# A change to a kernel

A Trainium2 kernel in Tile. Each change is traced through the code before it is run; then its result is given, and at the end why.

## The inputs

From the reference program:

~~~python
kernel_name = 'mk_decoder_preln_d2_seqx_r4_845cf4'
~~~

The reference program's inputs, by name, type and shape:

~~~text
x: float32 [8, 112, 512]
ctx_512: float32 [8, 375, 128]
L0_attn_Wq: float32 [512, 2048]
L0_attn_bq: float32 [2048]
L0_attn_Wk: float32 [512, 512]
L0_attn_bk: float32 [512]
L0_attn_Wv: float32 [512, 512]
L0_attn_bv: float32 [512]
L0_attn_Wo: float32 [2048, 512]
L0_attn_bo: float32 [512]
L0_attn_sinks: float32 [32]
L0_xattn_Wq: float32 [2048, 512]
L0_xattn_w_kc_q: float32 [16, 128, 384]
L0_xattn_w_kc_kv: float32 [16, 128, 128]
L0_xattn_W_qr: float32 [16, 384, 64]
L0_xattn_W_kr: float32 [16, 128, 64]
L0_xattn_Wo: float32 [512, 2048]
L0_ffn_w_fc: float32 [2048, 512]
L0_ffn_w_proj: float32 [512, 2048]
L1_attn_Wq: float32 [2048, 512]
L1_attn_Wk: float32 [512, 512]
L1_attn_Wv: float32 [512, 512]
L1_attn_Wo: float32 [512, 2048]
L1_xattn_Wq: float32 [512, 512]
L1_xattn_Wkv_expand: float32 [1024, 128]
L1_xattn_Wout: float32 [512, 512]
L1_ffn_Wg: float32 [2, 512, 8]
L1_ffn_bg: float32 [2, 8]
L1_ffn_Wup: float32 [6, 512, 256]
L1_ffn_bup: float32 [6, 256]
L1_ffn_Wsw: float32 [6, 256, 256]
L1_ffn_bsw: float32 [6, 256]
L1_ffn_Wdn: float32 [6, 256, 512]
L1_ffn_bdn: float32 [6, 512]
L1_ffn_Wsu: float32 [512, 512]
L1_ffn_bsu: float32 [512]
L1_ffn_Wsa: float32 [256, 256]
L1_ffn_bsa: float32 [256]
L1_ffn_Wsd: float32 [512, 512]
L1_ffn_bsd: float32 [512]
~~~

## The kernel

This version passes the check below.

~~~python
from contextlib import ExitStack
import numpy as np
import concourse.bass as bass
import concourse.tile as tile
from concourse import mybir
from concourse._compat import with_exitstack
F32 = mybir.dt.float32
AF = mybir.ActivationFunctionType
ALU = mybir.AluOpType
AX = mybir.AxisListType
P = 128
NB, T, D = 8, 112, 512
NC = D // P
HB = NB // 2
HT = HB * T
L, LC, NLC = 375, 125, 3
DCTX = 128
NEG = -1.0e30
G = 4
_CONSTS = {}
def _constants():
    f = np.float32
    def rope(layer, e, width):
        sign = np.where(np.arange(P) % width < width // 2, f(-1.0), f(1.0))[:, None]
        cos, sin, scale = np.cos(e).astype(f), np.sin(e).astype(f) * sign, f(width**-0.5)
        return {
            f"cosk{layer}": cos, f"sink{layer}": sin, f"cosq{layer}": cos * scale, f"sinq{layer}": sin * scale,
        }
    def freqs(n, dim):
        inv = (f(1.0) / f(10000.0) ** (np.arange(0, dim, 2, dtype=f) / f(dim))).astype(f)
        return np.arange(n, dtype=f)[:, None] * inv[None, :]
    def tall(a):
        out = np.zeros((P, a.shape[1]), f)
        out[: a.shape[0]] = a
        return out
    f0 = freqs(T, 64)
    e0 = np.concatenate([f0, f0], 1)
    e0 = np.concatenate([e0, e0], 1).T
    e1 = np.repeat(freqs(T, 128), 2, axis=1).T
    ek = np.repeat(freqs(L, DCTX), 2, axis=1)
    ck, sk = np.cos(ek).astype(f), np.sin(ek).astype(f)
    sk[:, : DCTX // 2] *= f(-1.0)
    def rows(a):
        return a.reshape(NLC, LC, DCTX).transpose(1, 0, 2).reshape(LC, NLC * DCTX)
    i, j = np.arange(T)[:, None], np.arange(T)[None, :]
    m0 = np.where((j > i) | (i - j >= 64), f(NEG), f(0.0)).astype(f)
    m1 = np.where(j > i, f(NEG), f(0.0)).astype(f)
    before = np.tile((np.arange(8)[None, :] < np.arange(8)[:, None]).astype(f).reshape(1, 64), (P, 1))
    parts = {
        "ident": np.eye(P, dtype=f),
        **rope(0, e0, 64),
        **rope(1, e1, 128),
        "mask0": tall(m0),
        "mask1": tall(m1),
        "before": before,
        "coskv": tall(rows(ck)),
        "sinkv": tall(rows(sk)),
        "ones": np.ones((P, P), f),
    }
    at, out = 0, []
    for name, a in parts.items():
        _CONSTS[name] = (at, a.shape[1])
        at += a.shape[1]
        out.append(a)
    return np.ascontiguousarray(np.concatenate(out, 1))
_COLS = {"bq": 16, "bk": 4, "bup": 12, "bsw": 12, "bsu": 4, "bsa": 2}
_ROWS = {"bv": 512, "bo": 512, "sinks": 32, "bg": 16}
def _spans(widths):
    at, out = 0, {}
    for k, n in widths.items():
        out[k] = (at, n)
        at += n
    return out, at
def _tiles(w):
    n = w.shape[0] // D
    return w.reshape(n, NC, P, D).transpose(0, 2, 1, 3).reshape(n, P, NC * D)
def _column_tiles(w):
    n = w.shape[1] // D
    return w.reshape(NC, P, n, D).transpose(2, 1, 0, 3).reshape(n, P, NC * D)
def _layout(a):
    out = {"x": a["x"], "ctx": a["ctx_512"], "consts": _constants()}
    wq = a["L0_attn_Wq"].reshape(D, 4, 2, 4, 64).transpose(0, 1, 3, 2, 4).reshape(D, 2048)
    bq = a["L0_attn_bq"].reshape(4, 2, 4, 64).transpose(0, 2, 1, 3).reshape(16, P)
    wo = a["L0_attn_Wo"].reshape(4, 2, 4, 64, D).transpose(0, 2, 1, 3, 4).reshape(2048, D)
    out["a_q"], out["a_o"] = _column_tiles(wq), _tiles(wo)
    out["a_kv"] = np.concatenate([_tiles(a["L0_attn_Wk"]), _tiles(a["L0_attn_Wv"])], 0)
    out["b_q"] = a["L0_xattn_Wq"].reshape(4, 4, P, D).transpose(0, 2, 1, 3).reshape(4, P, 4 * D)
    out["b_o"] = a["L0_xattn_Wo"].T.reshape(4, 4, P, D).transpose(0, 2, 1, 3).reshape(4, P, 4 * D)
    kcq = a["L0_xattn_w_kc_q"].reshape(4, 4, P, 3, P).transpose(0, 4, 1, 3, 2)
    out["b_kcq"] = kcq.reshape(4, P, 4 * 3 * P)
    qr = a["L0_xattn_W_qr"].reshape(4, 4, 3, P, 64).transpose(0, 3, 1, 2, 4)
    out["b_qr"] = qr.reshape(4, P, 4 * 3 * 64)
    kr = a["L0_xattn_W_kr"].reshape(4, 4, P, 64).transpose(0, 3, 1, 2)
    out["b_kr"] = kr.reshape(4, 64, 4 * P)
    kckv = a["L0_xattn_w_kc_kv"].reshape(4, 4, P, P).transpose(0, 2, 1, 3)
    out["b_kckv"] = kckv.reshape(4, P, 4 * P)
    out["c_w"] = np.concatenate([_column_tiles(a["L0_ffn_w_fc"].T), _tiles(a["L0_ffn_w_proj"].T)], 0)
    out["d_q"], out["d_o"] = _column_tiles(a["L1_attn_Wq"].T), _tiles(a["L1_attn_Wo"].T)
    out["d_kv"] = np.concatenate([_tiles(a["L1_attn_Wk"].T), _tiles(a["L1_attn_Wv"].T)], 0)
    out["e_qo"] = np.concatenate([_tiles(a["L1_xattn_Wq"].T), _tiles(a["L1_xattn_Wout"].T)], 0)
    out["e_kv"] = a["L1_xattn_Wkv_expand"].T
    up = a["L1_ffn_Wup"].reshape(3, 2, D, 256).transpose(0, 2, 1, 3).reshape(3, D, D)
    up = np.concatenate([up, a["L1_ffn_Wsu"][None]], 0)
    out["f_up"] = up.reshape(4, NC, P, D).transpose(0, 2, 1, 3).reshape(4, P, NC * D)
    dn = np.concatenate([a["L1_ffn_Wdn"].reshape(1536, D), a["L1_ffn_Wsd"]], 0)
    out["f_dn"] = _tiles(dn)
    sw = np.concatenate([a["L1_ffn_Wsw"], a["L1_ffn_Wsa"][None]], 0)
    out["f_sw"] = sw.reshape(7, 2, P, 256).transpose(2, 0, 1, 3).reshape(P, 14 * 256)
    out["f_g"] = a["L1_ffn_Wg"].reshape(2, NC, P, 8).transpose(2, 0, 1, 3).reshape(P, 64)
    out["f_bd"] = np.concatenate([a["L1_ffn_bdn"], a["L1_ffn_bsd"][None]], 0)
    cols = [bq, a["L0_attn_bk"], a["L1_ffn_bup"], a["L1_ffn_bsw"], a["L1_ffn_bsu"], a["L1_ffn_bsa"]]
    out["cols"] = np.concatenate([c.reshape(-1, P) for c in cols], 0).T
    rows = [a["L0_attn_bv"], a["L0_attn_bo"], a["L0_attn_sinks"], a["L1_ffn_bg"]]
    out["rows"] = np.concatenate([r.reshape(1, -1) for r in rows], 1)
    return {k: np.ascontiguousarray(v) for k, v in out.items()}
@with_exitstack
def decoder(ctx: ExitStack, tc: tile.TileContext, i: dict, out: bass.AP):
    nc = tc.nc
    cpool = ctx.enter_context(tc.tile_pool(name="cpool", bufs=1))
    wpool = ctx.enter_context(tc.tile_pool(name="wpool", bufs=8))
    xpool = ctx.enter_context(tc.tile_pool(name="xpool", bufs=2))
    spool = ctx.enter_context(tc.tile_pool(name="spool", bufs=4))
    x = cpool.tile([T, NB, D], F32, name="x")
    for b in range(NB):
        nc.sync.dma_start(out=x[:, b, :], in_=i["x"][b])
    consts = cpool.tile([P, i["consts"].shape[1]], F32, name="consts")
    nc.scalar.dma_start(out=consts, in_=i["consts"])
    def const(name, parts=P):
        at, n = _CONSTS[name]
        return consts[:parts, at : at + n]
    ident = const("ident")
    spans, n = _spans(_COLS)
    cols = cpool.tile([P, n], F32, name="cols")
    nc.scalar.dma_start(out=cols, in_=i["cols"])
    def col(name, k):
        return cols[:, spans[name][0] + k : spans[name][0] + k + 1]
    rspans, n = _spans(_ROWS)
    rows = cpool.tile([T, n], F32, name="rows")
    nc.scalar.dma_start(out=rows, in_=i["rows"].partition_broadcast(T))
    def row(name):
        return rows[:, rspans[name][0] : rspans[name][0] + rspans[name][1]]
    eps5 = cpool.tile([P, 1], F32, name="eps5")
    nc.vector.memset(eps5, 1e-5)
    eps6 = cpool.tile([P, 1], F32, name="eps6")
    nc.vector.memset(eps6, 1e-6)
    ctxT = cpool.tile([P, NB, T], F32, name="ctxT")
    def weight(src, name):
        t = wpool.tile([P, 4, D], F32, tag="w", name=name)
        nc.sync.dma_start(out=t.rearrange("p a b -> p (a b)"), in_=src)
        return t
    def mm(psum, name):
        return psum.tile([P, D], F32, tag="mm", name=name)
    def accumulate(ps, pairs):
        for k, (lhsT, rhs) in enumerate(pairs):
            nc.tensor.matmul(ps, lhsT, rhs, start=(k == 0), stop=(k == len(pairs) - 1))
    def bcols(b):
        return slice((b % HB) * T, (b % HB + 1) * T)
    def norm_scale(mv, eps, n, name):
        rstd = spool.tile([T, n], F32, tag="rstd", name=f"rstd_{name}")
        nc.scalar.activation(rstd, mv[:, :, 1], AF.Sqrt, bias=eps[:T])
        nc.vector.reciprocal(rstd, rstd)
        return rstd
    def layernorm(srcs, dsts, eps, name):
        n = len(srcs)
        mv = spool.tile([T, n, 2], F32, tag="mv", name=f"mv_{name}")
        for k, s in enumerate(srcs):
            st = spool.tile([T, 6], F32, tag="st", name=f"st_{name}_{k}")
            nc.vector.bn_stats(st, s)
            nc.vector.bn_aggr(mv[:, k, :], st)
        rstd = norm_scale(mv, eps, n, name)
        for k, (s, d) in enumerate(zip(srcs, dsts)):
            nc.vector.tensor_scalar(d, s, mv[:, k, 0:1], rstd[:, k : k + 1], ALU.subtract, ALU.mult)
    def transposed(psum, src, dst, name, tag="t"):
        pt = psum.tile([P, D], F32, tag=tag, name=f"pt_{name}")
        for c in range(NC):
            nc.tensor.transpose(pt[:, c * T : (c + 1) * T], src[:, c * P : (c + 1) * P], ident[:T, :T])
        nc.scalar.copy(dst, pt[:, :HT].rearrange("p (c t) -> p c t", c=NC))
    def normed_halves(pool, psum, name, tag="t"):
        halves = []
        for hf in range(2):
            xT = xpool.tile([P, NC, HT], F32, tag="xT", name=f"xT_{name}_{hf}")
            bs = range(hf * HB, (hf + 1) * HB)
            xn = [pool.tile([T, D], F32, tag="xn", name=f"xn_{name}_{b}") for b in bs]
            layernorm([x[:, b, :] for b in bs], xn, eps5, f"{name}_{hf}")
            for k, b in enumerate(bs):
                transposed(psum, xn[k], xT[:, :, bcols(b)], f"{name}_{b}", tag)
            halves.append(xT)
        return halves
    def softmax(pool, heads, n, scale, mask, sink, name):
        p = pool.tile([T, 4, n], F32, tag="p", name=f"p_{name}")
        nmax = spool.tile([T, 4], F32, tag="nmax", name=f"nmax_{name}")
        total = spool.tile([T, 4], F32, tag="total", name=f"total_{name}")
        if len(heads) == 1:
            ps = heads[0]
            if mask is not None:
                nc.vector.scalar_tensor_tensor(
                    p, ps, scale, mask.unsqueeze(1).to_broadcast([T, 4, n]), ALU.mult, ALU.add
                )
                src, scale = p, 1.0
            else:
                src = ps
            if sink is None:
                nc.vector.tensor_reduce(nmax, src, AX.X, ALU.max, negate=True)
            else:
                nc.vector.tensor_reduce(nmax, src, AX.X, ALU.max)
                nc.vector.tensor_tensor(nmax, nmax, sink, ALU.max)
                nc.vector.tensor_scalar(nmax, nmax, -1.0, None, ALU.mult)
            if scale != 1.0:
                nc.vector.tensor_scalar(nmax, nmax, scale, None, ALU.mult)
            for h in range(4):
                nc.scalar.activation(
                    p[:, h, :], src[:, h, :], AF.Exp, bias=nmax[:, h : h + 1], scale=scale,
                    accum_out=total[:, h : h + 1],
                )
        else:
            for h in range(4):
                ps = heads[h]()
                nc.vector.tensor_reduce(nmax[:, h : h + 1], ps, AX.X, ALU.max, negate=True)
                nc.scalar.activation(
                    p[:, h, :], ps, AF.Exp, bias=nmax[:, h : h + 1], scale=1.0, accum_out=total[:, h : h + 1]
                )
        if sink is not None:
            es = spool.tile([T, 4], F32, tag="es", name=f"es_{name}")
            nc.vector.tensor_tensor(es, sink, nmax, ALU.add)
            nc.scalar.activation(es, es, AF.Exp)
            nc.vector.tensor_tensor(total, total, es, ALU.add)
        nc.vector.reciprocal(total, total)
        nc.gpsimd.tensor_tensor(p, p, total.unsqueeze(2).to_broadcast([T, 4, n]), ALU.mult)
        return p
    def probs_transposed(pool, psum, p, name):
        pt = psum.tile([P, D], F32, tag="t", name=f"ppt_{name}")
        for h in range(4):
            nc.tensor.transpose(pt[:T, h * T : (h + 1) * T], p[:, h, :], ident[:T, :T])
        pT = pool.tile([T, 4 * T], F32, tag="pT", name=f"pT_{name}")
        nc.vector.tensor_copy(pT, pt[:T, : 4 * T])
        return pT
    def project_out(psum, b, pairs, name):
        ps = mm(psum, f"po_{name}_{b}")
        accumulate(ps[:T, :], pairs)
        nc.vector.tensor_tensor(x[:, b, :], x[:, b, :], ps[:T, :], ALU.add)
    def self_attention(layer, psum):
        l0 = layer == 0
        key = "ad"[layer]
        width = 64 if l0 else 128
        half = width // 2
        with tc.tile_pool(name=f"at{layer}", bufs=2, reuse_waits="tile") as pool:
            wk = weight(i[f"{key}_kv"][0], f"wk{layer}")
            wv = weight(i[f"{key}_kv"][1], f"wv{layer}")
            xT = normed_halves(pool, psum, f"at{layer}", "mm")
            v = pool.tile([T, NB, D], F32, tag="v", bufs=1, name=f"v{layer}")
            for b in range(NB):
                ps = mm(psum, f"pv{layer}_{b}")
                accumulate(ps[:T, :], [(xT[b // HB][:, c, bcols(b)], wv[:, c, :]) for c in range(NC)])
                if l0:
                    nc.vector.tensor_tensor(v[:, b, :], ps[:T, :], row("bv"), ALU.add)
                    nc.gpsimd.tensor_tensor(x[:, b, :], x[:, b, :], row("bo"), ALU.add)
                else:
                    nc.vector.tensor_copy(v[:, b, :], ps[:T, :])
            def roped(dst, w, at, xh, bias, which, name):
                cos, sin = (
                    const(f"{n}{which}{layer}").unsqueeze(1).to_broadcast([P, HB, T]) for n in ("cos", "sin")
                )
                ps = mm(psum, f"pr_{name}")
                accumulate(ps[:, :HT], [(w[:, c, at : at + P], xh[:, c, :]) for c in range(NC)])
                raw = pool.tile([P, HT], F32, tag="raw", bufs=3, name=f"raw_{name}")
                if bias is None:
                    nc.scalar.copy(raw, ps[:, :HT])
                else:
                    nc.scalar.activation(raw, ps[:, :HT], AF.Identity, bias=bias)
                turned = pool.tile([P, HT], F32, tag="turned", bufs=3, name=f"turned_{name}")
                for at in range(0, P, half):
                    other = at ^ half
                    nc.sync.dma_start(out=turned[at : at + half, :], in_=raw[other : other + half, :])
                by_batch = lambda t: t.rearrange("p (b t) -> p b t", b=HB)
                nc.gpsimd.tensor_tensor(by_batch(dst), by_batch(raw), cos, ALU.mult)
                nc.vector.tensor_tensor(by_batch(turned), by_batch(turned), sin, ALU.mult)
                nc.gpsimd.tensor_tensor(dst, dst, turned, ALU.add)
            def attend(g, units, qT, kT, oT, nm):
                ps = psum.tile([P, 8, P], F32, tag="s", bufs=1, name=f"ps_{nm}")
                for h in range(4):
                    for u, (b, s) in enumerate(units):
                        at = slice(s * width, (s + 1) * width)
                        nc.tensor.matmul(
                            ps[:T, 4 * u + h, :T], qT[at, h, bcols(b)], kT[at, bcols(b)], start=True, stop=True
                        )
                n = T + 1 if l0 else T
                p = pool.tile([T, 8, n], F32, tag="p", name=f"p_{nm}")
                src = ps[:T, :, :T]
                if l0:
                    nc.gpsimd.tensor_copy(p[:, :, T], row("sinks")[:, 8 * g : 8 * g + 8])
                    nc.vector.tensor_tensor(
                        p[:, :, :T], src, const("mask0", T).unsqueeze(1).to_broadcast([T, 8, T]), ALU.add
                    )
                    src = p
                nmax = spool.tile([T, 8], F32, tag="nmax", name=f"nmax_{nm}")
                nc.vector.tensor_reduce(nmax, src, AX.X, ALU.max, negate=True)
                total = spool.tile([T, 8], F32, tag="total", name=f"total_{nm}")
                for h in range(8):
                    nc.scalar.activation(
                        p[:, h, :], src[:, h, :], AF.Exp, bias=nmax[:, h : h + 1], accum_out=total[:, h : h + 1]
                    )
                nc.vector.reciprocal(total, total)
                nc.gpsimd.tensor_tensor(
                    p[:, :, :T], p[:, :, :T], total.unsqueeze(2).to_broadcast([T, 8, T]), ALU.mult
                )
                pt = psum.tile([P, 8, P], F32, tag="t", bufs=1, name=f"ppt_{nm}")
                for h in range(8):
                    nc.tensor.transpose(pt[:T, h, :T], p[:, h, :T], ident[:T, :T])
                pT = pool.tile([T, 8, T], F32, tag="pT", name=f"pT_{nm}")
                nc.vector.tensor_copy(pT, pt[:T, :, :T])
                banks = 1 if l0 else 2
                po = psum.tile([P, banks, D], F32, tag="o", bufs=2 // banks, name=f"po_{nm}")
                for u, (b, s) in enumerate(units):
                    at, kv = slice(s * width, (s + 1) * width), g * (P // width) + s
                    nc.tensor.matmul(
                        po[at, 0 if l0 else u, :HT], v[:, b, kv * width : (kv + 1) * width],
                        pT[:, 4 * u : 4 * u + 4, :].rearrange("p h q -> p (h q)"), start=True, stop=True,
                    )
                for u, b in enumerate(sorted({b for b, _ in units})):
                    nc.scalar.copy(oT[:, :, bcols(b)], po[:, u, :HT].rearrange("p (h q) -> p h q", h=4))
            for g in range(G):
                wq = weight(i[f"{key}_q"][g], f"wq{layer}_{g}")
                wo = weight(i[f"{key}_o"][g], f"wo{layer}_{g}")
                if g % 2 == 0:
                    wos, oTs = [], []
                wos.append(wo)
                for hf in range(2):
                    nm = f"{layer}_{g}_{hf}"
                    kT = pool.tile([P, HT], F32, tag="kT", name=f"kT_{nm}")
                    roped(kT, wk, g * P, xT[hf], col("bk", g) if l0 else None, "k", f"k_{nm}")
                    qT = pool.tile([P, 4, HT], F32, tag="qT", name=f"qT_{nm}")
                    for c in range(4):
                        roped(qT[:, c, :], wq, c * P, xT[hf], col("bq", 4 * g + c) if l0 else None, "q", f"q_{nm}_{c}")
                    if g % 2 == 0:
                        oTs.append(pool.tile([P, 8, HT], F32, tag="oT", name=f"oT_{nm}"))
                    oT = oTs[hf]
                    bs = list(range(hf * HB, (hf + 1) * HB))
                    units = [[(b, 0), (b, 1)] for b in bs] if l0 else [[(b, 0), (b + 1, 0)] for b in bs[::2]]
                    for k, unit in enumerate(units):
                        attend(g, unit, qT, kT, oT[:, 4 * (g % 2) : 4 * (g % 2) + 4, :], f"{nm}_{k}")
                    if g % 2:
                        for b in bs:
                            project_out(
                                psum, b, [(oT[:, c, bcols(b)], wos[c // 4][:, c % 4, :]) for c in range(8)], nm
                            )
    def folded_weights(pool, psum, g):
        wq = weight(i["b_q"][g], f"bq_{g}")
        woT = weight(i["b_o"][g], f"bo_{g}")
        kcq = pool.tile([P, 4, 3, P], F32, tag="kcq", bufs=1, name=f"kcq_{g}")
        nc.sync.dma_start(out=kcq.rearrange("p a b c -> p (a b c)"), in_=i["b_kcq"][g])
        qr = pool.tile([P, 4, 3, 64], F32, tag="qr", bufs=1, name=f"qr_{g}")
        nc.sync.dma_start(out=qr.rearrange("p a b c -> p (a b c)"), in_=i["b_qr"][g])
        kr = pool.tile([64, 4, P], F32, tag="kr", bufs=1, name=f"kr_{g}")
        nc.sync.dma_start(out=kr.rearrange("p a b -> p (a b)"), in_=i["b_kr"][g])
        kckv = pool.tile([P, 4, P], F32, tag="kckv", bufs=1, name=f"kckv_{g}")
        nc.sync.dma_start(out=kckv.rearrange("p a b -> p (a b)"), in_=i["b_kckv"][g])
        ps = mm(psum, f"pB_{g}")
        for h in range(4):
            accumulate(ps[:64, h * P : (h + 1) * P], [(qr[:, h, c, :], kcq[:, h, c, :]) for c in range(3)])
        rk = pool.tile([64, 4, P], F32, tag="rk", bufs=1, name=f"rk_{g}")
        nc.vector.tensor_copy(rk.rearrange("p a b -> p (a b)"), ps[:64, :])
        ps = mm(psum, f"pA_{g}")
        for h in range(4):
            nc.tensor.matmul(ps[:, h * P : (h + 1) * P], rk[:, h, :], kr[:, h, :], start=True, stop=True)
        kd = pool.tile([P, 4, P], F32, tag="kd", bufs=1, name=f"kd_{g}")
        nc.vector.tensor_copy(kd.rearrange("p a b -> p (a b)"), ps)
        m = wpool.tile([P, NC, D], F32, tag="w", name=f"m_{g}")
        for c in range(NC):
            ps = mm(psum, f"pM_{g}_{c}")
            for h in range(4):
                nc.tensor.matmul(
                    ps[:, h * P : (h + 1) * P], wq[:, h, c * P : (c + 1) * P], kd[:, h, :], start=True, stop=True
                )
            nc.scalar.copy(m[:, c, :], ps)
        vo = wpool.tile([P, 4, D], F32, tag="w", name=f"vo_{g}")
        for h in range(4):
            ps = mm(psum, f"pV_{g}_{h}")
            nc.tensor.matmul(ps, kckv[:, h, :], woT[:, h, :], start=True, stop=True)
            nc.vector.tensor_copy(vo[:, h, :], ps)
        return m, vo
    def load_context(pool, psum, kv, kvT):
        cosk = const("coskv", LC).rearrange("p (c d) -> p c d", c=NLC)
        sink = const("sinkv", LC).rearrange("p (c d) -> p c d", c=NLC)
        hd = DCTX // 2
        for b in range(NB):
            raw = pool.tile([LC, NLC, DCTX], F32, tag="raw", bufs=2, name=f"ctx_{b}")
            nc.sync.dma_start(out=raw, in_=i["ctx"][b].rearrange("(c p) d -> p c d", p=LC))
            by = pool.tile([LC, NLC, DCTX], F32, tag="by", bufs=1, name=f"ctxr_{b}")
            nc.gpsimd.tensor_tensor(by[:, :, :hd], raw[:, :, hd:], sink[:, :, :hd], ALU.mult)
            nc.gpsimd.tensor_tensor(by[:, :, hd:], raw[:, :, :hd], sink[:, :, hd:], ALU.mult)
            nc.vector.tensor_tensor(kv[:, b], raw, cosk, ALU.mult)
            nc.vector.tensor_tensor(kv[:, b], kv[:, b], by, ALU.add)
            pt = psum.tile([P, D], F32, tag="t", name=f"pkv_{b}")
            for c in range(NLC):
                nc.tensor.transpose(pt[:, c * LC : (c + 1) * LC], kv[:, b, c, :], ident[:LC, :LC])
            nc.tensor.transpose(pt[:, L : L + T], raw[:T, 0, :], ident[:T, :T])
            nc.scalar.copy(kvT[:, b, :], pt[:, :L])
            nc.vector.tensor_copy(ctxT[:, b, :], pt[:, L : L + T])
    def cross_attention_0(psum):
        with tc.tile_pool(name="xa0", bufs=2) as pool:
            kv = pool.tile([LC, NB, NLC, DCTX], F32, tag="kv", bufs=1, name="kv")
            kvT = pool.tile([P, NB, L], F32, tag="kvT", bufs=1, name="kvT")
            load_context(pool, psum, kv, kvT)
            xT = normed_halves(pool, psum, "xa0")
            for g in range(G):
                m, vo = folded_weights(pool, psum, g)
                for hf in range(2):
                    nm = f"x0_{g}_{hf}"
                    uT = pool.tile([P, 4, HT], F32, tag="uT", bufs=1, name=f"uT_{nm}")
                    for h in range(4):
                        ps = mm(psum, f"pu_{nm}_{h}")
                        accumulate(
                            ps[:, :HT], [(m[:, c, h * P : (h + 1) * P], xT[hf][:, c, :]) for c in range(NC)]
                        )
                        nc.scalar.copy(uT[:, h, :], ps[:, :HT])
                    oT = pool.tile([P, 4, HT], F32, tag="oT", bufs=1, name=f"oT_{nm}")
                    for b in range(hf * HB, (hf + 1) * HB):
                        def scores(h, b=b):
                            ps = psum.tile([P, D], F32, tag="s", name=f"ps_{nm}_{b}_{h}")
                            nc.tensor.matmul(ps[:T, :L], uT[:, h, bcols(b)], kvT[:, b, :], start=True, stop=True)
                            return ps[:T, :L]
                        p = softmax(
                            pool, [lambda h=h: scores(h) for h in range(4)], L, 1.0, None, None, f"{nm}_{b}"
                        )
                        po = psum.tile([P, D], F32, tag="o", name=f"po_{nm}_{b}")
                        for c in range(NLC):
                            pt = psum.tile([P, D], F32, tag="t", name=f"ppt_{nm}_{b}_{c}")
                            for h in range(4):
                                nc.tensor.transpose(
                                    pt[:LC, h * T : (h + 1) * T], p[:, h, c * LC : (c + 1) * LC], ident[:T, :T]
                                )
                            pT = pool.tile([LC, 4 * T], F32, tag="pT", name=f"pT_{nm}_{b}_{c}")
                            nc.vector.tensor_copy(pT, pt[:LC, : 4 * T])
                            nc.tensor.matmul(
                                po[:, : 4 * T], kv[:, b, c, :], pT, start=(c == 0), stop=(c == NLC - 1)
                            )
                        nc.scalar.copy(oT[:, :, bcols(b)], po[:, : 4 * T].rearrange("p (h q) -> p h q", h=4))
                    for b in range(hf * HB, (hf + 1) * HB):
                        project_out(psum, b, [(oT[:, h, bcols(b)], vo[:, h, :]) for h in range(4)], nm)
    def ternarize(pool, psum, ws, name):
        part = spool.tile([P, 4], F32, tag="tern", name=f"part_{name}")
        for k, w in enumerate(ws):
            nc.vector.tensor_reduce(part[:, k : k + 1], w, AX.XY, ALU.add, apply_absolute_value=True)
        one = spool.tile([P, 1], F32, tag="tern1", name=f"one_{name}")
        nc.vector.tensor_reduce(one, part, AX.X, ALU.add)
        ps = mm(psum, f"pg_{name}")
        nc.tensor.matmul(ps[:, 0:1], const("ones"), one, start=True, stop=True)
        gamma = pool.tile([P, 1], F32, tag=f"gamma_{name}", bufs=1, name=f"gamma_{name}")
        nc.vector.tensor_scalar(gamma, ps[:, 0:1], 1.0 / (4 * D * D), None, ALU.mult)
        up = spool.tile([P, 1], F32, tag="up", name=f"up_{name}")
        nc.vector.tensor_scalar(up, gamma, 1e-6, 0.5, ALU.add, ALU.mult)
        down = spool.tile([P, 1], F32, tag="down", name=f"down_{name}")
        nc.vector.tensor_scalar(down, up, -1.0, None, ALU.mult)
        for k, w in enumerate(ws):
            for c in range(4):
                low = pool.tile([P, D], F32, tag="low", name=f"low_{name}_{k}_{c}")
                nc.vector.tensor_scalar(low, w[:, c, :], down, None, ALU.is_lt)
                nc.vector.scalar_tensor_tensor(w[:, c, :], w[:, c, :], up, low, ALU.is_gt, ALU.subtract)
        return gamma
    def quantize(v, name):
        lim = float(np.float32(128.0 - 1e-6))
        g = spool.tile([T, 1], F32, tag="qg", name=f"qg_{name}")
        nc.vector.tensor_reduce(g, v, AX.X, ALU.max, apply_absolute_value=True)
        r = spool.tile([T, 1], F32, tag="qr", name=f"qr_{name}")
        nc.vector.reciprocal(r, g)
        nc.vector.tensor_scalar(r, r, 128.0, None, ALU.mult)
        nc.vector.tensor_scalar(g, g, 1.0 / 128.0, None, ALU.mult)
        nc.vector.tensor_scalar(v, v, r, lim, ALU.mult, ALU.min)
        nc.vector.tensor_scalar(v, v, -lim, g, ALU.max, ALU.mult)
    def ffn_0(psum):
        with tc.tile_pool(name="ff0", bufs=2) as pool:
            w = [weight(i["c_w"][k], f"cw_{k}") for k in range(8)]
            w1, w2 = w[:4], w[4:]
            g1 = ternarize(pool, psum, w1, "fc")
            g2 = ternarize(pool, psum, w2, "proj")
            for hf in range(2):
                bs = list(range(hf * HB, (hf + 1) * HB))
                y = [pool.tile([T, D], F32, tag="y", bufs=5, name=f"y_{b}") for b in bs]
                layernorm([x[:, b, :] for b in bs], y, eps5, f"ff0y_{hf}")
                layernorm(y, y, eps6, f"ff0z_{hf}")
                for k, b in enumerate(bs):
                    quantize(y[k], f"y_{b}")
                    yT = pool.tile([P, NC, T], F32, tag="yT", name=f"yT_{b}")
                    transposed(psum, y[k], yT, f"ff0_{b}")
                    h = pool.tile([T, 4 * D], F32, tag="h", name=f"h_{b}")
                    st = spool.tile([T, 4, 6], F32, tag="hst", name=f"hst_{b}")
                    for n in range(4):
                        ps = mm(psum, f"ph_{b}_{n}")
                        accumulate(ps[:T, :], [(yT[:, c, :], w1[n][:, c, :]) for c in range(NC)])
                        nc.scalar.activation(h[:, n * D : (n + 1) * D], ps[:T, :], AF.Gelu, scale=g1[:T])
                        nc.vector.bn_stats(st[:, n, :], h[:, n * D : (n + 1) * D])
                    mv = spool.tile([T, 1, 2], F32, tag="hmv", name=f"hmv_{b}")
                    nc.vector.bn_aggr(mv[:, 0, :], st.rearrange("p a b -> p (a b)"))
                    rstd = norm_scale(mv, eps6, 1, f"h_{b}")
                    nc.vector.tensor_scalar(h, h, mv[:, 0, 0:1], rstd, ALU.subtract, ALU.mult)
                    quantize(h, f"h_{b}")
                    hT = pool.tile([P, 4, NC, T], F32, tag="hT", name=f"hT_{b}")
                    for n in range(4):
                        transposed(psum, h[:, n * D : (n + 1) * D], hT[:, n], f"ff0h_{b}_{n}")
                    po = psum.tile([P, D], F32, tag="o", name=f"po_ff0_{b}")
                    accumulate(po[:T, :], [(hT[:, n, c, :], w2[n][:, c, :]) for n in range(4) for c in range(NC)])
                    nc.vector.scalar_tensor_tensor(x[:, b, :], po[:T, :], g2[:T], x[:, b, :], ALU.mult, ALU.add)
    def cross_attention_1(psum):
        with tc.tile_pool(name="xa1", bufs=2) as pool:
            wq = weight(i["e_qo"][0], "eq")
            wo = weight(i["e_qo"][1], "eo")
            wkv = pool.tile([P, 2 * D], F32, tag="wkv", bufs=1, name="wkv")
            nc.sync.dma_start(out=wkv, in_=i["e_kv"])
            kT = pool.tile([P, 4, NB, T], F32, tag="kT", bufs=1, name="ekT")
            for c in range(4):
                for hf in range(2):
                    ps = mm(psum, f"pek_{c}_{hf}")
                    nc.tensor.matmul(
                        ps[:, :HT], wkv[:, c * P : (c + 1) * P],
                        ctxT[:, hf * HB : (hf + 1) * HB, :].rearrange("p b t -> p (b t)"), start=True, stop=True,
                    )
                    nc.scalar.copy(
                        kT[:, c, hf * HB : (hf + 1) * HB, :].rearrange("p b t -> p (b t)"), ps[:, :HT]
                    )
            v = pool.tile([T, NB, D], F32, tag="v", bufs=1, name="ev")
            for b in range(NB):
                ps = mm(psum, f"pev_{b}")
                nc.tensor.matmul(ps[:T, :], ctxT[:, b, :], wkv[:, D:], start=True, stop=True)
                nc.vector.tensor_copy(v[:, b, :], ps[:T, :])
            xT = normed_halves(pool, psum, "xa1")
            for hf in range(2):
                qT = pool.tile([P, 4, HT], F32, tag="qT", name=f"eqT_{hf}")
                for c in range(4):
                    ps = mm(psum, f"peq_{hf}_{c}")
                    accumulate(ps[:, :HT], [(wq[:, k, c * P : (c + 1) * P], xT[hf][:, k, :]) for k in range(NC)])
                    nc.scalar.copy(qT[:, c, :], ps[:, :HT])
                for b in range(hf * HB, (hf + 1) * HB):
                    po = psum.tile([P, D], F32, tag="o", name=f"peo_{b}")
                    for s in range(4):
                        at = slice(32 * s, 32 * s + 32)
                        ps = psum.tile([P, D], F32, tag="s", name=f"pes_{b}_{s}")
                        for c in range(4):
                            nc.tensor.matmul(
                                ps[:T, c * T : (c + 1) * T], qT[at, c, bcols(b)], kT[at, c, b, :], start=True, stop=True
                            )
                        p = softmax(
                            pool, [ps[:T, : 4 * T].rearrange("p (h k) -> p h k", h=4)], T, 32**-0.5,
                            const("mask1", T), None, f"e_{b}_{s}",
                        )
                        pT = probs_transposed(pool, psum, p, f"e_{b}_{s}")
                        for c in range(4):
                            nc.tensor.matmul(
                                po[at, c * T : (c + 1) * T], v[:, b, c * P + 32 * s : c * P + 32 * s + 32],
                                pT[:, c * T : (c + 1) * T], start=True, stop=True,
                            )
                    oT = pool.tile([P, 4, T], F32, tag="oT", name=f"eoT_{b}")
                    nc.scalar.copy(oT, po[:, : 4 * T].rearrange("p (h q) -> p h q", h=4))
                    project_out(psum, b, [(oT[:, c, :], wo[:, c, :]) for c in range(4)], "e")
    def ffn_1(psum):
        with tc.tile_pool(name="ff1", bufs=2) as pool:
            up = [weight(i["f_up"][g], f"fup_{g}") for g in range(G)]
            dn = [weight(i["f_dn"][g], f"fdn_{g}") for g in range(G)]
            sw = pool.tile([P, 7, 2, 256], F32, tag="sw", bufs=1, name="sw")
            nc.sync.dma_start(out=sw.rearrange("p a b c -> p (a b c)"), in_=i["f_sw"])
            wg = pool.tile([P, 2, NC, 8], F32, tag="wg", bufs=1, name="wg")
            nc.sync.dma_start(out=wg.rearrange("p a b c -> p (a b c)"), in_=i["f_g"])
            bd = pool.tile([7, D], F32, tag="bd", bufs=1, name="bd")
            nc.sync.dma_start(out=bd, in_=i["f_bd"])
            res = pool.tile([T, NB, D], F32, tag="res", bufs=1, name="res")
            nxt = pool.tile([T, NB, D], F32, tag="nxt", bufs=1, name="nxt")
            for hf in range(2):
                bs = range(hf * HB, (hf + 1) * HB)
                layernorm([x[:, b, :] for b in bs], [res[:, b, :] for b in bs], eps5, f"ff1_{hf}")
            for b in range(NB):
                nc.gpsimd.tensor_tensor(x[:, b, :], x[:, b, :], res[:, b, :], ALU.add)
            def route(j, xT):
                pg = psum.tile([P, D], F32, tag="s", name=f"pgate_{j}")
                for b in range(NB):
                    accumulate(
                        pg[:T, 8 * b : 8 * b + 8],
                        [(xT[b // HB][:, c, bcols(b)], wg[:, j, c, :]) for c in range(NC)],
                    )
                gate = pool.tile([T, NB, 8], F32, tag="gate", name=f"gate_{j}")
                nc.vector.tensor_tensor(
                    gate, pg[:T, : 8 * NB].rearrange("p (b e) -> p b e", b=NB),
                    row("bg")[:, 8 * j : 8 * j + 8].unsqueeze(1).to_broadcast([T, NB, 8]), ALU.add,
                )
                shape = [T, NB, 8, 8]
                mine, other = gate.unsqueeze(3).to_broadcast(shape), gate.unsqueeze(2).to_broadcast(shape)
                more = pool.tile(shape, F32, tag="more", bufs=1, name=f"more_{j}")
                same = pool.tile(shape, F32, tag="same", bufs=1, name=f"same_{j}")
                nc.vector.tensor_tensor(more, other, mine, ALU.is_gt)
                nc.vector.tensor_tensor(same, other, mine, ALU.is_equal)
                before = const("before", T).rearrange("p (e f) -> p e f", e=8).unsqueeze(1).to_broadcast(shape)
                nc.vector.tensor_tensor(same, same, before, ALU.mult)
                nc.vector.tensor_tensor(more, more, same, ALU.add)
                w = pool.tile([T, NB, 8], F32, tag="wr", name=f"wr_{j}")
                nc.vector.tensor_reduce(w, more, AX.X, ALU.add)
                nc.vector.tensor_scalar(w, w, 5.5, None, ALU.is_lt)
                top = spool.tile([T, NB], F32, tag="top", name=f"top_{j}")
                nc.vector.tensor_reduce(top, gate, AX.X, ALU.max)
                nc.vector.tensor_tensor(gate, gate, top.unsqueeze(2).to_broadcast([T, NB, 8]), ALU.subtract)
                nc.scalar.activation(gate, gate, AF.Exp)
                nc.vector.tensor_tensor(w, w, gate, ALU.mult)
                nc.vector.tensor_reduce(top, w, AX.X, ALU.add)
                nc.vector.reciprocal(top, top)
                nc.vector.tensor_tensor(w, w, top.unsqueeze(2).to_broadcast([T, NB, 8]), ALU.mult)
                nc.vector.memset(w[:, :, 6:7], 1.0)
                nc.vector.memset(w[:, :, 7:8], 0.0)
                wT = pool.tile([8, NB, T], F32, tag="wT", name=f"wT_{j}")
                for hf in range(2):
                    pt = psum.tile([P, D], F32, tag="t", name=f"pwT_{j}_{hf}")
                    for k in range(HB):
                        nc.tensor.transpose(pt[:8, k * T : (k + 1) * T], w[:, hf * HB + k, :], ident[:T, :T])
                    nc.scalar.copy(
                        wT[:, hf * HB : (hf + 1) * HB, :], pt[:8, :HT].rearrange("p (b t) -> p b t", b=HB)
                    )
                return w, wT
            for j in range(2):
                src, dst, base = (res, nxt, res) if j == 0 else (nxt, x, x)
                xT = []
                for hf in range(2):
                    t = xpool.tile([P, NC, HT], F32, tag="xT", name=f"xT_ff1_{j}_{hf}")
                    for b in range(hf * HB, (hf + 1) * HB):
                        transposed(psum, src[:, b, :], t[:, :, bcols(b)], f"ff1_{j}_{b}")
                    xT.append(t)
                w, wT = route(j, xT)
                for g in [3, 0, 1, 2]:
                    shared = g == 3
                    for hf in range(2):
                        bs = range(hf * HB, (hf + 1) * HB)
                        h3 = pool.tile([P, 4, HT], F32, tag="h3", name=f"h3_{j}_{g}_{hf}")
                        for e in range(2):
                            nm = f"{j}_{g}_{hf}_{e}"
                            n = 2 * g + e
                            h1 = pool.tile([P, 2, HT], F32, tag="h1", name=f"h1_{nm}")
                            for c in range(2):
                                ps = mm(psum, f"pf1_{nm}_{c}")
                                at = e * 256 + c * P
                                accumulate(
                                    ps[:, :HT], [(up[g][:, k, at : at + P], xT[hf][:, k, :]) for k in range(NC)]
                                )
                                bias = col("bsu", 2 * e + c) if shared else col("bup", 2 * n + c)
                                nc.scalar.activation(h1[:, c, :], ps[:, :HT], AF.Identity, bias=bias)
                            for c in range(2):
                                ps = mm(psum, f"pf2_{nm}_{c}")
                                wi = 6 if shared else n
                                accumulate(
                                    ps[:, :HT],
                                    [(sw[:, wi, k, c * P : (c + 1) * P], h1[:, k, :]) for k in range(2)],
                                )
                                s = pool.tile([P, HT], F32, tag="silu", name=f"silu_{nm}_{c}")
                                bias = col("bsa", c) if shared else col("bsw", 2 * n + c)
                                nc.scalar.activation(s, ps[:, :HT], AF.Silu, bias=bias)
                                nc.gpsimd.tensor_tensor(h3[:, 2 * e + c, :], s, h1[:, c, :], ALU.mult)
                            if not shared:
                                for b in bs:
                                    po = psum.tile([P, D], F32, tag="o", name=f"po_{nm}_{b}")
                                    accumulate(
                                        po[:T, :],
                                        [(h3[:, 2 * e + c, bcols(b)], dn[g][:, 2 * e + c, :]) for c in range(2)],
                                    )
                                    nc.vector.scalar_tensor_tensor(
                                        dst[:, b, :], po[:T, :], w[:, b, n : n + 1], dst[:, b, :], ALU.mult, ALU.add
                                    )
                        if shared:
                            for b in bs:
                                po = psum.tile([P, D], F32, tag="o", name=f"po_{j}_{g}_{b}")
                                accumulate(
                                    po[:T, :],
                                    [(h3[:, c, bcols(b)], dn[g][:, c, :]) for c in range(4)] + [(wT[:7, b, :], bd)],
                                )
                                nc.vector.tensor_tensor(dst[:, b, :], base[:, b, :], po[:T, :], ALU.add)
    stages = [
        lambda psum: self_attention(0, psum), cross_attention_0, ffn_0,
        lambda psum: self_attention(1, psum), cross_attention_1, ffn_1,
    ]
    for k, stage in enumerate(stages):
        with tc.tile_pool(name=f"psum{k}", bufs=2, space=bass.MemoryType.PSUM, reuse_waits="tile") as psum:
            stage(psum)
    for b in range(NB):
        nc.sync.dma_start(out=out[b], in_=x[:, b, :])
def kernel(**inputs):
    import concourse.bacc as bacc
    from concourse.bass_utils import run_bass_kernel_spmd
    arrays = _layout({k: np.asarray(v) for k, v in inputs.items()})
    nc = bacc.Bacc("TRN2", target_bir_lowering=False, num_devices=1)
    args = {
        k: nc.dram_tensor(f"in_{k}_dram", a.shape, mybir.dt.from_np(a.dtype), kind="ExternalInput").ap()
        for k, a in arrays.items()
    }
    out = nc.dram_tensor("out_0_dram", (NB, T, D), F32, kind="ExternalOutput").ap()
    with tile.TileContext(nc) as tc:
        decoder(tc, args, out)
    r = run_bass_kernel_spmd(nc, [{f"in_{k}_dram": a for k, a in arrays.items()}], core_ids=[0])
    return r.results[0]["out_0_dram"]
~~~

## The check

Each version is built for the chip and then run in the instruction-level simulator with its race detector on. The run must end, and the outputs must be finite and agree with the reference within bounds. A version can fail by a data race, a semaphore race, a deadlock, NaN or inf, wrong values, a read of memory that it has not written, or a refusal by the build. The simulator fills memory that was never written with NaN and refuses most reads of bytes that still belong to an earlier tile. Tile gives a tile its slot at its first write; tiles of one tag take their slots in the order in which the code first writes them, while other ready work may be reordered; a deadlock over slots is found when the kernel is built.

## Change 1, to the kernel above

~~~diff
--- before.py
+++ after.py
@@ -5,6 +5,7 @@
 from concourse import mybir
 from concourse._compat import with_exitstack
 F32 = mybir.dt.float32
+F32R = mybir.dt.float32r
 AF = mybir.ActivationFunctionType
 ALU = mybir.AluOpType
 AX = mybir.AxisListType
@@ -117,7 +118,7 @@
 def decoder(ctx: ExitStack, tc: tile.TileContext, i: dict, out: bass.AP):
     nc = tc.nc
     cpool = ctx.enter_context(tc.tile_pool(name="cpool", bufs=1))
-    wpool = ctx.enter_context(tc.tile_pool(name="wpool", bufs=8))
+    wpool = ctx.enter_context(tc.tile_pool(name="wpool", bufs=6))
     xpool = ctx.enter_context(tc.tile_pool(name="xpool", bufs=2))
     spool = ctx.enter_context(tc.tile_pool(name="spool", bufs=4))
     x = cpool.tile([T, NB, D], F32, name="x")
@@ -144,8 +145,8 @@
     eps6 = cpool.tile([P, 1], F32, name="eps6")
     nc.vector.memset(eps6, 1e-6)
     ctxT = cpool.tile([P, NB, T], F32, name="ctxT")
-    def weight(src, name):
-        t = wpool.tile([P, 4, D], F32, tag="w", name=name)
+    def weight(src, name, pool=None, tag="w", bufs=None):
+        t = (pool or wpool).tile([P, 4, D], F32, tag=tag, bufs=bufs, name=name)
         nc.sync.dma_start(out=t.rearrange("p a b -> p (a b)"), in_=src)
         return t
     def mm(psum, name):
@@ -437,9 +438,10 @@
                         nc.scalar.copy(oT[:, :, bcols(b)], po[:, : 4 * T].rearrange("p (h q) -> p h q", h=4))
                     for b in range(hf * HB, (hf + 1) * HB):
                         project_out(psum, b, [(oT[:, h, bcols(b)], vo[:, h, :]) for h in range(4)], nm)
-    def ternarize(pool, psum, ws, name):
+    def ternarize(pool, psum, src, name):
+        raw = [weight(src[k], f"{name}_{k}") for k in range(4)]
         part = spool.tile([P, 4], F32, tag="tern", name=f"part_{name}")
-        for k, w in enumerate(ws):
+        for k, w in enumerate(raw):
             nc.vector.tensor_reduce(part[:, k : k + 1], w, AX.XY, ALU.add, apply_absolute_value=True)
         one = spool.tile([P, 1], F32, tag="tern1", name=f"one_{name}")
         nc.vector.tensor_reduce(one, part, AX.X, ALU.add)
@@ -451,55 +453,97 @@
         nc.vector.tensor_scalar(up, gamma, 1e-6, 0.5, ALU.add, ALU.mult)
         down = spool.tile([P, 1], F32, tag="down", name=f"down_{name}")
         nc.vector.tensor_scalar(down, up, -1.0, None, ALU.mult)
-        for k, w in enumerate(ws):
+        signs = []
+        for k, w in enumerate(raw):
+            t = pool.tile([P, 4, D], F32R, tag=f"sign_{name}", bufs=4, name=f"sign_{name}_{k}")
             for c in range(4):
                 low = pool.tile([P, D], F32, tag="low", name=f"low_{name}_{k}_{c}")
                 nc.vector.tensor_scalar(low, w[:, c, :], down, None, ALU.is_lt)
-                nc.vector.scalar_tensor_tensor(w[:, c, :], w[:, c, :], up, low, ALU.is_gt, ALU.subtract)
-        return gamma
-    def quantize(v, name):
-        lim = float(np.float32(128.0 - 1e-6))
-        g = spool.tile([T, 1], F32, tag="qg", name=f"qg_{name}")
-        nc.vector.tensor_reduce(g, v, AX.X, ALU.max, apply_absolute_value=True)
-        r = spool.tile([T, 1], F32, tag="qr", name=f"qr_{name}")
+                nc.vector.scalar_tensor_tensor(t[:, c, :], w[:, c, :], up, low, ALU.is_gt, ALU.subtract)
+            signs.append(t)
+        return signs, gamma
+    def centred_scale(mv, high, low, n, name):
+        g = spool.tile([T, n], F32, tag="qg", name=f"qg_{name}")
+        nc.vector.tensor_tensor(high, high, mv[:, :, 0], ALU.subtract)
+        nc.vector.tensor_tensor(low, mv[:, :, 0], low, ALU.subtract)
+        nc.vector.tensor_tensor(g, high, low, ALU.max)
+        r = spool.tile([T, n], F32, tag="qr", name=f"qr_{name}")
+        nc.vector.tensor_scalar(g, g, 1.0 / 128.0, None, ALU.mult)
         nc.vector.reciprocal(r, g)
-        nc.vector.tensor_scalar(r, r, 128.0, None, ALU.mult)
-        nc.vector.tensor_scalar(g, g, 1.0 / 128.0, None, ALU.mult)
-        nc.vector.tensor_scalar(v, v, r, lim, ALU.mult, ALU.min)
-        nc.vector.tensor_scalar(v, v, -lim, g, ALU.max, ALU.mult)
+        return g, r
+    LIM = float(np.float32(128.0 - 1e-6))
+    def split_transposed(pool, psum, src, bufs, name):
+        pt = psum.tile([P, D], F32, tag="t", name=f"pt_{name}")
+        for c in range(NC):
+            nc.tensor.transpose(pt[:, c * T : (c + 1) * T], src[:, c * P : (c + 1) * P], ident[:T, :T])
+        top = pool.tile([P, NC, T], F32R, tag="top_" + name[0], bufs=bufs, name=f"top_{name}")
+        rest = pool.tile([P, NC, T], F32R, tag="rest_" + name[0], bufs=bufs, name=f"rest_{name}")
+        flat = lambda t: t.rearrange("p c t -> p (c t)")
+        nc.scalar.copy(flat(top), pt[:, :HT])
+        nc.vector.tensor_tensor(flat(rest), pt[:, :HT], flat(top).bitcast(F32), ALU.subtract)
+        return top, rest
     def ffn_0(psum):
-        with tc.tile_pool(name="ff0", bufs=2) as pool:
-            w = [weight(i["c_w"][k], f"cw_{k}") for k in range(8)]
-            w1, w2 = w[:4], w[4:]
-            g1 = ternarize(pool, psum, w1, "fc")
-            g2 = ternarize(pool, psum, w2, "proj")
+        with tc.tile_pool(name="ff0", bufs=2, reuse_waits="tile") as pool:
+            w1, g1 = ternarize(pool, psum, i["c_w"], "fc")
+            w2, g2 = ternarize(pool, psum, i["c_w"][4:], "proj")
             for hf in range(2):
                 bs = list(range(hf * HB, (hf + 1) * HB))
-                y = [pool.tile([T, D], F32, tag="y", bufs=5, name=f"y_{b}") for b in bs]
-                layernorm([x[:, b, :] for b in bs], y, eps5, f"ff0y_{hf}")
-                layernorm(y, y, eps6, f"ff0z_{hf}")
+                mv = spool.tile([T, HB, 2], F32, tag="mv", name=f"mv_ff0_{hf}")
+                high = spool.tile([T, HB], F32, tag="yhigh", name=f"yhigh_{hf}")
+                low = spool.tile([T, HB], F32, tag="ylow", name=f"ylow_{hf}")
                 for k, b in enumerate(bs):
-                    quantize(y[k], f"y_{b}")
-                    yT = pool.tile([P, NC, T], F32, tag="yT", name=f"yT_{b}")
-                    transposed(psum, y[k], yT, f"ff0_{b}")
+                    st = spool.tile([T, 6], F32, tag="st", name=f"st_ff0_{b}")
+                    nc.vector.bn_stats(st, x[:, b, :])
+                    nc.vector.bn_aggr(mv[:, k, :], st)
+                    nc.vector.tensor_reduce(high[:, k : k + 1], x[:, b, :], AX.X, ALU.max)
+                    nc.vector.tensor_reduce(low[:, k : k + 1], x[:, b, :], AX.X, ALU.min)
+                yg, yr = centred_scale(mv, high, low, HB, f"y_{hf}")
+                r5 = norm_scale(mv, eps5, HB, f"ff0y_{hf}")
+                nc.vector.tensor_tensor(yg, yg, r5, ALU.mult)
+                nc.vector.tensor_tensor(r5, r5, r5, ALU.mult)
+                nc.vector.tensor_tensor(mv[:, :, 1], mv[:, :, 1], r5, ALU.mult)
+                r6 = norm_scale(mv, eps6, HB, f"ff0z_{hf}")
+                nc.vector.tensor_tensor(yg, yg, r6, ALU.mult)
+                nc.vector.tensor_scalar(yg, yg, g1[:T], None, ALU.mult)
+                for k, b in enumerate(bs):
+                    y = pool.tile([T, D], F32, tag="y", name=f"y_{b}")
+                    nc.vector.tensor_scalar(
+                        y, x[:, b, :], mv[:, k, 0:1], yr[:, k : k + 1], ALU.subtract, ALU.mult
+                    )
+                    nc.vector.tensor_scalar(y, y, LIM, -LIM, ALU.min, ALU.max)
+                    parts = split_transposed(pool, psum, y, 2, f"y_{b}")
                     h = pool.tile([T, 4 * D], F32, tag="h", name=f"h_{b}")
                     st = spool.tile([T, 4, 6], F32, tag="hst", name=f"hst_{b}")
+                    hhigh = spool.tile([T, 4], F32, tag="hhigh", name=f"hhigh_{b}")
+                    hlow = spool.tile([T, 4], F32, tag="hlow", name=f"hlow_{b}")
                     for n in range(4):
                         ps = mm(psum, f"ph_{b}_{n}")
-                        accumulate(ps[:T, :], [(yT[:, c, :], w1[n][:, c, :]) for c in range(NC)])
-                        nc.scalar.activation(h[:, n * D : (n + 1) * D], ps[:T, :], AF.Gelu, scale=g1[:T])
-                        nc.vector.bn_stats(st[:, n, :], h[:, n * D : (n + 1) * D])
-                    mv = spool.tile([T, 1, 2], F32, tag="hmv", name=f"hmv_{b}")
-                    nc.vector.bn_aggr(mv[:, 0, :], st.rearrange("p a b -> p (a b)"))
-                    rstd = norm_scale(mv, eps6, 1, f"h_{b}")
-                    nc.vector.tensor_scalar(h, h, mv[:, 0, 0:1], rstd, ALU.subtract, ALU.mult)
-                    quantize(h, f"h_{b}")
-                    hT = pool.tile([P, 4, NC, T], F32, tag="hT", name=f"hT_{b}")
+                        accumulate(ps[:T, :], [(p[:, c, :], w1[n][:, c, :]) for c in range(NC) for p in parts])
+                        hn = h[:, n * D : (n + 1) * D]
+                        nc.scalar.activation(hn, ps[:T, :], AF.Gelu, scale=yg[:, k : k + 1])
+                        nc.vector.bn_stats(st[:, n, :], hn)
+                        nc.vector.tensor_reduce(hhigh[:, n : n + 1], hn, AX.X, ALU.max)
+                        nc.vector.tensor_reduce(hlow[:, n : n + 1], hn, AX.X, ALU.min)
+                    hmv = spool.tile([T, 1, 2], F32, tag="hmv", name=f"hmv_{b}")
+                    nc.vector.bn_aggr(hmv[:, 0, :], st.rearrange("p a b -> p (a b)"))
+                    ends = spool.tile([T, 2], F32, tag="ends", name=f"ends_{b}")
+                    nc.vector.tensor_reduce(ends[:, 0:1], hhigh, AX.X, ALU.max)
+                    nc.vector.tensor_reduce(ends[:, 1:2], hlow, AX.X, ALU.min)
+                    hg, hr = centred_scale(hmv, ends[:, 0:1], ends[:, 1:2], 1, f"h_{b}")
+                    shift = spool.tile([T, 1], F32, tag="shift", name=f"shift_{b}")
+                    nc.vector.tensor_scalar(shift, hmv[:, 0, 0:1], hr, -1.0, ALU.mult, ALU.mult)
+                    po = psum.tile([P, D], F32, tag="o", name=f"po_ff0_{b}")
+                    pairs = []
                     for n in range(4):
-                        transposed(psum, h[:, n * D : (n + 1) * D], hT[:, n], f"ff0h_{b}_{n}")
-                    po = psum.tile([P, D], F32, tag="o", name=f"po_ff0_{b}")
-                    accumulate(po[:T, :], [(hT[:, n, c, :], w2[n][:, c, :]) for n in range(4) for c in range(NC)])
-                    nc.vector.scalar_tensor_tensor(x[:, b, :], po[:T, :], g2[:T], x[:, b, :], ALU.mult, ALU.add)
+                        hn = h[:, n * D : (n + 1) * D]
+                        nc.scalar.activation(hn, hn, AF.Identity, bias=shift, scale=hr)
+                        nc.vector.tensor_scalar(hn, hn, LIM, -LIM, ALU.min, ALU.max)
+                        parts = split_transposed(pool, psum, hn, 4, f"h_{b}_{n}")
+                        pairs += [(p[:, c, :], w2[n][:, c, :]) for c in range(NC) for p in parts]
+                    accumulate(po[:T, :], pairs)
+                    rstd = norm_scale(hmv, eps6, 1, f"h_{b}")
+                    nc.vector.tensor_scalar(hg, hg, rstd, g2[:T], ALU.mult, ALU.mult)
+                    nc.vector.scalar_tensor_tensor(x[:, b, :], po[:T, :], hg, x[:, b, :], ALU.mult, ALU.add)
     def cross_attention_1(psum):
         with tc.tile_pool(name="xa1", bufs=2) as pool:
             wq = weight(i["e_qo"][0], "eq")
@@ -554,7 +598,7 @@
     def ffn_1(psum):
         with tc.tile_pool(name="ff1", bufs=2) as pool:
             up = [weight(i["f_up"][g], f"fup_{g}") for g in range(G)]
-            dn = [weight(i["f_dn"][g], f"fdn_{g}") for g in range(G)]
+            dn = [weight(i["f_dn"][g], f"fdn_{g}", *((pool, "dn", 2) if g < 2 else ())) for g in range(G)]
             sw = pool.tile([P, 7, 2, 256], F32, tag="sw", bufs=1, name="sw")
             nc.sync.dma_start(out=sw.rearrange("p a b c -> p (a b c)"), in_=i["f_sw"])
             wg = pool.tile([P, 2, NC, 8], F32, tag="wg", bufs=1, name="wg")
~~~

### Trace

1. The diff hunk by hunk.
   - `F32R` is added as a dtype name.
   - `wpool` goes from 8 to 6 slots of 4*512*4 = 8192 bytes.
   - `weight` gains `pool`, `tag` and `bufs`.
   - `ternarize` loads its own four raw tiles in tag "w" and writes signs to F32R tiles, tags `sign_fc` and `sign_proj`, 4 slots each.
   - `quantize` is replaced by `centred_scale`, `LIM` and `split_transposed` (tags top_y, rest_y, top_h, rest_h; PSUM tag "t").
   - `ffn_0` is rewritten around max/min statistics, with new spool tags yhigh, ylow, hhigh, hlow, ends, shift; its pool gets `reuse_waits="tile"`.
   - `ffn_1` puts `dn[0]` and `dn[1]` into its own pool, tag "dn", 2 slots.

2. Do six "w" slots starve attention? First writes run wk, wv, wq0, wo0, wq1, wo1: six. wq2 needs a seventh. wk and wv are read until g = 3, but wq0 is last read by `roped` at g = 0, and nothing before that read needs wq2. wo0 and wo1 are freed by `project_out` at g = 1. At g = 3 the live set is wk, wv, wo2, wq3, wo3: five. A strict rotation would put wq2 on wk's slot, but the old code's ninth tile, wq3, would also have met wk while wk was needed at g = 3; slots come from whichever are free. No cycle.

3. Cross-attention 0 holds bq, bo, m and vo per g. The next bq and bo take the two spare slots, and m of the next g takes a slot that bq or bo of this g gave up after `pM` and `pV`, all of which precede it. Cross-attention 1 holds two.

4. In `ffn_0` the fc raw tiles take four slots. The proj raw tiles 0 and 1 take two more; proj 2 waits until fc raw 0 is consumed by its `scalar_tensor_tensor` into `t[:, c, :]`. Those writes go to another tag and depend only on gamma of fc. The fc set never waits on a proj tile. In `ffn_1`, up (4) plus dn[2] and dn[3] make exactly six, all live to the end; dn[0] and dn[1] fill "dn". The call `*((pool, "dn", 2) if g < 2 else ())` fills `pool, tag, bufs` in that order.

5. Does the space fit in `ffn_0`? Adding up bytes per partition, padded to 32:
   - cpool: x 16384, consts 2208*4 = 8832, cols 224, rows 4288, eps 64, ctxT 3584: 33376.
   - wpool 49152; xpool 2*7168 = 14336.
   - spool: nineteen tags of 32 and hst of 96, times 4: 2816.
   - ff0: signs 65536, low 4096, y 4096, y parts 4*1792 = 7168, h 16384, h parts 8*1792 = 14336, gammas 64: 111680.
   
   The total is 211360. The Trainium skill puts usable space at about 208 KiB, which is 212992 at 224 less 16. It fits by about 1,500 bytes, a thin margin.

6. `ffn_1`: 99680 for the shared pools, and for ff1: dn 16384, sw 14336, wg 256, bd 2048, res and nxt 32768, gate 512, more and same 4096, wr 512, wT 7168, h3 14336, h1 7168, silu 3584, or 103168. Total 202848. The other stages lost 16384 from wpool and gained only small spool tags.

7. PSUM in `ffn_0` has tags mm, t and o at 2 banks each, six of eight. `pt[:, :HT]` is 448 fp32, inside one bank.

8. Are the F32R operands legal? Both matmul operands are F32R: `p[:, c, :]` from `top` or `rest`, and `w1[n][:, c, :]` from the signs. Each has a compute writer with an F32R output: `nc.scalar.copy(flat(top), ...)`, the subtract into `rest`, and the is_gt/subtract into `t`. No DMA fills one, so no cast is needed. The transposes stay F32 against F32 `ident`. The output `ps[:T, :]` is fp32, 512 columns, one bank.

9. The subtract reads `pt` from PSUM and `flat(top).bitcast(F32)` from SBUF. The Trainium skill allows VectorE one PSUM tensor input, and this has one. ScalarE and VectorE both read `pt`, but the second needs `top` from the first, so the two reads cannot overlap; Tile also serializes the bank. Is precision lost? `rest` is the remainder after rounding in `top`, and signs are 0 or ±1, so the two products together recover nearly the full fp32 value.

10. Slots of the parts. For y, top_y has 2 slots and one tile live per b. For h, all four n are in `pairs` before `accumulate(po[:T, :], pairs)`, and top_h and rest_h have exactly 4. At b + 1 the first top_h write waits for the accumulation at b, which needs nothing later. `name[0]` is "y" or "h", so each tag keeps one shape and bufs value.

11. Long-lived small tiles. `yg` (qg) and `yr` (qr) live across a half while four h tiles pass through the same 4-slot tag. For b = 0, 1, 2 three slots remain; the fourth h tile can take one freed by the first, whose `hg` is consumed at the end of b = 0. Even in rotation the fourth meets `yg`, whose last read is the Gelu of k = 3, earlier than that write. `rstd` has r5 and r6 ended before the h ones. `mv` has one tile per half.

12. Values, first half. `high - mean` and `mean - low` give max|x - mean|; g is that over 128, r its reciprocal. The old path normalised twice, scaled by 128/max, clipped and rescaled by max/128. Positive factors r5 and r6 cancel in the scaled value, so `y` equals it, and the rescale becomes g*r5*r6. `yg` is multiplied by r5 before r5 is squared in place; then `mv[:, :, 1]` becomes var*r5², which is what the second normalisation sees, since its mean is zero up to rounding. r6 uses eps6. g1 is folded in and the old `scale=g1[:T]` goes. Means in `mv[:, k, 0:1]` are untouched.

13. Values, second half. `shift` = -mean*hr; Identity with `scale=hr, bias=shift` gives (h - mean)*hr, then clipping. `hg` = max/128, times rstd, times g2, applied after the matmul as a per-row factor. That matches. The two pointer scalars rstd and `g2[:T]` are both F32, one dtype, as the Trainium skill requires of a pair. `LIM` rounds to 128.0, as before.

14. Written before read: each column of `mv`, `high`, `low`, `hhigh`, `hlow`, `ends` and `st` is filled before being read. All 448 columns of `top` and `rest` are written, all 2048 of `h`, and all four c of each sign tile. x of b is read by statistics and y before its single update, and Tile tracks those.

15. Weighing. No cycle, unwritten byte or altered formula was found. The riskiest new access is the F32R matmul with split operands, supported by `rest` being taken against `flat(top).bitcast(F32)` and by F32R writers on both sides. The remaining doubts are the margin of about 1,500 bytes and builder rules on F32R and bitcast that no printed line settles. The forecast is a pass; a build refusal would be the next likeliest result.

Verdict before the run: it passes the check (chance of passing: 83 in 100).

### Result

The version passed the check.

## Why change 1 passed

A near version deadlocked:

~~~text
DeadlockException: Deadlock detected!
Tile fdn_2_8959 (needed by I-8960, InstDMACopy from kernel.py::150) is waiting for a slot of tag 'w' of pool 'wpool' (bufs=6); all of that tag's slots are held by fdn_0_8955, fdn_1_8957, fup_0_8947, fup_1_8949, fup_2_8951, fup_3_8953.
Tile h3_0_0_0_9294 (needed by I-9313, InstTensorTensor from kernel.py::694) is waiting for a slot of tag 'h3' of pool 'ff1' (bufs=2); all of that tag's slots are held by h3_0_3_0_9136, h3_0_3_1_9215.
Tile silu_0_0_0_1_0_9352 (needed by I-9353, InstActivation from kernel.py::693) is waiting for a slot of tag 'silu' of pool 'ff1' (bufs=2); all of that tag's slots are held by silu_0_0_0_0_0_9311, silu_0_0_0_0_1_9317.
[cut]
~~~

From that version to this one:

~~~diff
--- before.py
+++ after.py
@@ -146,6 +146,6 @@
     nc.vector.memset(eps6, 1e-6)
     ctxT = cpool.tile([P, NB, T], F32, name="ctxT")
-    def weight(src, name):
-        t = wpool.tile([P, 4, D], F32, tag="w", name=name)
+    def weight(src, name, pool=None, tag="w", bufs=None):
+        t = (pool or wpool).tile([P, 4, D], F32, tag=tag, bufs=bufs, name=name)
         nc.sync.dma_start(out=t.rearrange("p a b -> p (a b)"), in_=src)
         return t
@@ -599,5 +599,5 @@
         with tc.tile_pool(name="ff1", bufs=2) as pool:
             up = [weight(i["f_up"][g], f"fup_{g}") for g in range(G)]
-            dn = [weight(i["f_dn"][g], f"fdn_{g}") for g in range(G)]
+            dn = [weight(i["f_dn"][g], f"fdn_{g}", *((pool, "dn", 2) if g < 2 else ())) for g in range(G)]
             sw = pool.tile([P, 7, 2, 256], F32, tag="sw", bufs=1, name="sw")
             nc.sync.dma_start(out=sw.rearrange("p a b c -> p (a b c)"), in_=i["f_sw"])
~~~

The place most likely to break was `ffn_1`. It needs eight weight tiles, four `up` and four `dn`, and `wpool` now has `bufs=6`. The line that keeps it right is `dn = [weight(..., *((pool, "dn", 2) if g < 2 else ())) ...]`: `dn[0]` and `dn[1]` go to tag "dn" with two slots, so tag "w" holds exactly six.

The near version lacks this. Its message shows `fdn_2_8959` waiting for tag 'w', with all six slots held by `fup_0` to `fup_3`, `fdn_0` and `fdn_1`. The loop `for g in [3, 0, 1, 2]` reads `dn[3]` first, and `fdn_3` is first written after `fdn_2`. The shared `po` therefore cannot run. The two h3 tiles `h3_0_3_0_9136` and `h3_0_3_1_9215` stay held, `h3_0_0_0_9294` waits, and no `dn[0]` or `dn[1]` read finishes to free a slot. The `up` tiles are also needed again at j = 1.

The deciding rule, tiles of one tag being first written in code order into limited slots, comes from the stated check; the holders come from the message. The near version gives no program. The passing version was not run on a chip.

The trace in hindsight. Step 4 decided it: it counts up plus `dn[2]` and `dn[3]` as "exactly six" and the other two as filling "dn". The space totals recount: 211360 and 202848 bytes, margin about 1,500.

Step 2 is false in "wk and wv are read until g = 3": `wv` is last read in the `v` loop before g = 0. The live set at g = 3 is thus wk, wo2, wq3, wo3, four and not "five"; its conclusion stands.

Step 4's "all live to the end" is too wide: `up[3]` and `dn[3]` are last read at g = 3 of j = 1, first in that order.

The pass settles the build's acceptance of the space and of the F32R and bitcast operands, which step 15 left open.

To carry over. When a change cuts the slots of a shared weight tag, count for each stage the tiles of that tag that must be live together, and check that those moved to another tag bring the count within the new `bufs`, using the order in which they are first written and last read.
